# A change to a kernel

A Trainium2 kernel in Tile for eight cores. Each change is traced through the code before it is run; then its result is given, and at the end why.

## The inputs

From the reference program:

~~~python
kernel_name = 'mk_hybrid_d1_jaxref_r8_5f1b7d'
~~~

The reference program's inputs, by name, type and shape, before any split over the cores:

~~~text
L0_attn_a_x: bfloat16 [8, 512, 128]
L0_attn_a_w_qkv: bfloat16 [128, 384]
L0_attn_a_b_qkv: bfloat16 [384]
L0_attn_a_w_out: bfloat16 [128, 128]
L0_attn_a_b_out: bfloat16 [128]
L0_attn_a_ln_g: bfloat16 [128]
L0_attn_a_ln_b: bfloat16 [128]
L0_attn_b_Wq: bfloat16 [128, 128]
L0_attn_b_Wk: bfloat16 [128, 128]
L0_attn_b_Wv: bfloat16 [128, 128]
L0_attn_b_Wo: bfloat16 [128, 128]
L0_ffn_Wr: bfloat16 [8, 128]
L0_ffn_br: bfloat16 [8]
L0_ffn_W1: bfloat16 [8, 512, 128]
L0_ffn_b1: bfloat16 [8, 512]
L0_ffn_W2: bfloat16 [8, 128, 512]
L0_ffn_b2: bfloat16 [8, 128]
L0_ffn_ln_w: bfloat16 [128]
L0_ffn_ln_b: bfloat16 [128]
~~~

## The kernel

This version passes the check below.

~~~python
import numpy as np
import ml_dtypes
import concourse.bass as bass
import concourse.tile as tile
from concourse import mybir
F = mybir.dt.float32
B = mybir.dt.bfloat16
R = mybir.dt.float32r
ACT = mybir.ActivationFunctionType
ALU = mybir.AluOpType
AX = mybir.AxisListType
def input_shard_spec():
    return {"L0_attn_a_x": (("core_a", "core_b", "hbm"), None, None)}
def _consts():
    ident = np.eye(128, dtype=np.float32)
    cent = ident - 1.0 / 128.0
    blk = np.full((128, 128), -1e30, np.float32)
    for h in range(16):
        blk[8 * h:8 * h + 8, 8 * h:8 * h + 8] = 0.0
    caus = np.where(np.arange(128)[:, None] > np.arange(128)[None, :], -1e30, 0.0).astype(np.float32)
    fold = ident.copy()
    fold[:, 127] = -1.0
    fold[127, :] = 0.0
    rows = np.zeros((128, 3), np.float32)
    r = np.arange(128) % 32
    rows[:, 0] = (r == 24)
    rows[:, 1] = np.where((r >= 16) & (r < 24), -1.0, np.where(r == 24, 1.0, 0.0))
    rows[:, 2] = np.where((r >= 8) & (r < 16), -1.0, 0.0)
    return np.concatenate([ident, fold.T, caus, cent, blk, fold, rows, -ident[:, 0:8]], axis=1).astype(ml_dtypes.bfloat16)
def kernel(tc, ins, outs):
    nc = tc.nc
    V, A, G, T, S = nc.vector, nc.scalar, nc.gpsimd, nc.tensor, nc.sync
    I = {k[3:]: v for k, v in ins.items()}
    cb_d = nc.inline_tensor(_consts(), name="cb_np")
    with tc.sbuf_pool(name="per", bufs=1) as P, tc.sbuf_pool(name="wk", bufs=2) as W, \
            tc.psum_pool(name="big", bufs=2) as PB, tc.psum_pool(name="ac", bufs=1) as PA, tc.psum_pool(name="sm", bufs=1) as PS, \
            tc.psum_pool(name="half", bufs=2) as PY:
        def per(name, shape, dt):
            return P.tile(shape, dt, name=name)
        def view(t, shape):
            n = int(np.prod(shape[1:]))
            v = t[0:shape[0], 0:n]
            if len(shape) == 3:
                v = v.rearrange("p (a b) -> p a b", b=shape[2])
            return v
        def sm(shape, dt=F):
            return view(PS.tile([128, 512 if dt == F else 1024], dt, name="sm", tag="sm"), shape)
        def acc(shape):
            return view(PA.tile([128, 512], F, name="acc", tag="acc"), shape)
        def big(shape):
            return view(PB.tile([128, 1024], F, name="big", tag="big"), shape)
        def half(shape):
            return view(PY.tile([128, 512], F, name="half", tag="half"), shape)
        x = per("x", [128, 4, 128], B)
        cb = per("cb", [128, 779], B)
        wqkv = per("wqkv", [128, 384], B)
        gb = per("gb", [128, 2], B)
        brow = per("brow", [1, 512], B)
        wout = per("wout", [128, 128], B)
        w1n = per("w1n", [128, 32, 128], B)
        w1t = per("w1t", [128, 32, 128], B)
        w2t = per("w2t", [128, 4, 8, 128], B)
        wrn = per("wrn", [8, 128], B)
        brr = per("brr", [128, 8], B)
        b2p = per("b2p", [128, 128], B)
        lnwb = per("lnwb", [128, 2, 128], B)
        bw = per("bw", [128, 4, 128], B)
        row = lambda ap: ap.rearrange("(a d) -> a d", a=1)
        col = lambda ap: ap.rearrange("(p a) -> p a", a=1)
        zb = per("zb", [128, 512], B)
        G.memset(zb[:], 0.0)
        G.memset(brr[:], 0.0)
        G.memset(b2p[:], 0.0)
        S.dma_start(out=x[:], in_=I["attn_a_x"][0].rearrange("(h p b) d -> p h b d", p=128, b=2))
        A.dma_start(out=cb[:], in_=cb_d[:, :])
        A.dma_start(out=wqkv[:], in_=I["attn_a_w_qkv"][:, :])
        S.dma_start(out=gb[:, 0:1], in_=col(I["attn_a_ln_g"]))
        S.dma_start(out=gb[:, 1:2], in_=col(I["attn_a_ln_b"]))
        S.dma_start(out=brow[:, 0:384], in_=row(I["attn_a_b_qkv"]))
        S.dma_start(out=wout[:], in_=I["attn_a_w_out"][:, :])
        S.dma_start(out=brow[:, 384:512], in_=row(I["attn_a_b_out"]))
        S.dma_start_transpose(out=w1n[:].rearrange("p a b -> p (a b)"), in_=I["ffn_W1"].rearrange("e f d -> (e f) d"))
        S.dma_start(out=w1t[127:128, :, :], in_=I["ffn_b1"].rearrange("e (c p) -> (e c) p", p=128).unsqueeze(0))
        S.dma_start(out=wrn[:], in_=I["ffn_Wr"][:, :])
        S.dma_start(out=brr[127:128, :], in_=row(I["ffn_br"]))
        S.dma_start_transpose(out=w2t[:].rearrange("p c e h -> p c (e h)"), in_=I["ffn_W2"].rearrange("e h f -> (e h) f"))
        S.dma_start(out=b2p[0:8, :], in_=I["ffn_b2"][:, :])
        S.dma_start(out=lnwb[:, 0, :], in_=row(I["ffn_ln_w"]).broadcast_to([128, 128]))
        S.dma_start(out=lnwb[:, 1, :], in_=row(I["ffn_ln_b"]).broadcast_to([128, 128]))
        for i, n in enumerate(("Wq", "Wk", "Wv", "Wo")):
            S.dma_start(out=bw[:, i, :], in_=I["attn_b_" + n][:, :])
        identb, unfoldb, causb = cb[:, 0:128], cb[:, 128:256], cb[:, 256:384]
        centb, blkb, foldb = cb[:, 384:512], cb[:, 512:640], cb[:, 640:768]
        ident = per("ident", [128, 128], F)
        foldr = per("foldr", [128, 128], R)
        rows = per("rows", [128, 3], F)
        ones_row = per("ones_row", [1, 128], B)
        mhalf = per("mhalf", [128, 8], F)
        dum = per("dum", [128, 8], F)
        cwpad = per("cwpad", [128, 4, 128], B)
        vx = per("vx", [128, 4, 16, 9], B)
        wqP = per("wqP", [128, 512], R)
        wkP = per("wkP", [128, 512], R)
        wvt = per("wvt", [128, 128], R)
        wot = per("wot", [128, 128], B)
        wrt = per("wrt", [128, 8], R)
        xhb = [per("xhb%d" % h, [128, 256], B) for h in range(2)]
        xhr = [per("xhr%d" % h, [128, 256], R) for h in range(2)]
        xaT = per("xaT", [128, 512], R)
        kp = per("kp", [128, 4, 512], B)
        qs = per("qs", [128, 4, 512], B)
        x1 = per("x1", [128, 4, 128], F)
        x2 = [per("x2%d" % h, [128, 2, 128], F) for h in range(2)]
        x3 = [per("x3%d" % h, [128, 2, 128], F) for h in range(2)]
        x4 = [per("x4%d" % h, [128, 2, 128], B) for h in range(2)]
        every = [per("every%d" % h, [128, 8, 256], B) for h in range(2)]
        E = mybir.EngineType
        def rsqrt(out, in_):
            G.tensor_tensor(out=out, in0=in_, in1=mhalf[:, 0:in_.shape[1]], op=ALU.pow)
        class Stats:
            def __init__(self, blocks, eps, nm):
                n = len(blocks)
                st = W.tile([128, n, 6], F, name="st_" + nm, tag="st")
                self.ag = ag = W.tile([128, n, 2], F, name="ag_" + nm, tag="ag")
                ve = W.tile([128, n], F, name="ve_" + nm, tag="ve")
                self.rs = W.tile([128, n], F, name="rs_" + nm, tag="rs")
                for i, b in enumerate(blocks):
                    V.bn_stats(out=st[:, i, :], in_=b)
                for i in range(n):
                    V.bn_aggr(out=ag[:, i, :], in_=st[:, i, :])
                V.tensor_scalar(out=ve[:], in0=ag[:, :, 1], scalar1=eps, scalar2=None, op0=ALU.add)
                rsqrt(self.rs[:], ve[:])
        class Norm:
            def __init__(self, nm, xs):
                self.nm, self.xs = nm, xs
            def a(self):
                self.s = Stats([self.xs[:, b, :] for b in range(2)], 1e-5, self.nm)
            def b(self):
                self.xh = W.tile([128, 2, 128], F, name="xh_" + self.nm, tag="xh")
                for b in range(2):
                    V.tensor_scalar(out=self.xh[:, b, :], in0=self.xs[:, b, :], scalar1=self.s.ag[:, b, 0:1], scalar2=self.s.rs[:, b:b + 1],
                                    op0=ALU.subtract, op1=ALU.mult)
            def c(self):
                self.xp = sm([128, 256])
                for b in range(2):
                    T.transpose(self.xp[:, 128 * b:128 * b + 128], self.xh[:, b, :], ident[:])
        with tc.manual_schedule(engines={E.PE, E.Activation, E.DVE, E.Pool}):
            V.memset(mhalf[:], -0.5)
            V.memset(ones_row[:], 1.0)
            A.activation(dum[:], mhalf[:], ACT.Exp)
            for h in range(2):
                V.tensor_scalar(out=xhr[h][96:128, :], in0=zb[96:128, 0:256], scalar1=1.0, scalar2=None, op0=ALU.add)
                G.memset(xhb[h][96:128, :], 1.0)
            G.memset(cwpad[:], 0.0)
            wu = big([128, 1024])
            for k in range(8):
                T.matmul(wu[:, 512 * (k % 2):512 * (k % 2) + 512], lhsT=zb[:, 0:128], rhs=zb[:], start=True, stop=True)
            st = per("st_x", [128, 4, 6], F)
            ag = per("ag_x", [128, 4, 2], F)
            for b in range(4):
                V.bn_stats(out=st[:, b, :], in_=x[:, b, :])
            for b in range(4):
                V.bn_aggr(out=ag[:, b, :], in_=st[:, b, :])
            v2 = per("v2", [128, 8], F)
            V.tensor_scalar(out=v2[:, 0:4], in0=ag[:, :, 1], scalar1=1.0 + 1e-5, scalar2=1e-10, op0=ALU.mult, op1=ALU.add)
            r2 = per("r2", [128, 8], F)
            rsqrt(r2[:, 0:4], v2[:, 0:4])
            V.tensor_scalar(out=v2[:, 4:8], in0=ag[:, :, 1], scalar1=1e-5, scalar2=None, op0=ALU.add)
            rsqrt(r2[:, 4:8], v2[:, 4:8])
            xTp = sm([128, 512], B)
            for b in range(4):
                T.transpose(xTp[:, 128 * b:128 * b + 128], x[:, b, :], identb)
            xT = per("xT", [128, 512], B)
            gf = per("gf", [128, 2], F)
            V.tensor_copy(gf[:], gb[:])
            gc = per("gc", [128, 128], F)
            V.tensor_scalar(out=gc[:], in0=centb, scalar1=gf[:, 0:1], scalar2=None, op0=ALU.mult)
            wf = per("wf", [128, 384], F)
            A.copy(wf[:], wqkv[:])
            kvp = big([128, 2, 512])
            T.matmul(kvp[:, 0, 0:256], lhsT=gc[:], rhs=wf[:, 128:384], start=True, stop=True)
            cbp = kvp[:, 1, 0:256]
            T.matmul(cbp, lhsT=gb[:, 1:2].broadcast_to([128, 128]), rhs=wqkv[:, 128:384], start=True, stop=False)
            T.matmul(cbp, lhsT=ones_row[:], rhs=brow[:, 128:384], start=False, stop=True)
            A.copy(xT[:], xTp)
            wkv = per("wkv", [128, 2, 256], B)
            A.copy(wkv[:, 0, :], kvp[:, 0, 0:256])
            V.tensor_tensor(out=wkv[:, 1, :], in0=kvp[:, 0, 0:256], in1=wkv[:, 0, :], op=ALU.subtract)
            ckv = per("ckv", [128, 256], F)
            A.copy(ckv[:], cbp)
            aqp = sm([128, 129])
            T.matmul(aqp[:, 0:128], lhsT=wf[:, 0:128], rhs=gc[:], start=True, stop=True)
            T.matmul(aqp[:, 128:129], lhsT=wqkv[:, 0:128], rhs=gb[:, 1:2], start=True, stop=False)
            T.matmul(aqp[:, 128:129], lhsT=brow[:, 0:128], rhs=ones_row[:, 0:1], start=False, stop=True)
            aq = per("aq", [128, 130], F)
            A.copy(aq[:, 0:129], aqp)
            woutf = per("woutf", [128, 128], F)
            A.copy(woutf[:], wout[:])
            V.tensor_copy(ident[:], identb)
            kv = per("kv", [128, 4, 256], F)
            kvb = big([128, 4, 256])
            for k in range(2):
                for b in range(4):
                    T.matmul(kvb[:, b, :], lhsT=xT[:, 128 * b:128 * b + 128], rhs=wkv[:, k, :], start=k == 0 and b % 2 == 0, stop=k == 1, skip_group_check=True)
            for b in range(4):
                V.scalar_tensor_tensor(out=kv[:, b, :], in0=kvb[:, b, :], scalar=r2[:, b:b + 1], in1=ckv[:], op0=ALU.mult, op1=ALU.add)
            ktv = acc([128, 128])
            for b in range(4):
                T.matmul(ktv, lhsT=kv[:, b, 0:128], rhs=kv[:, b, 128:256], start=b == 0, stop=b == 3)
            def w1_prep(q):
                wp = big([128, 8, 128])
                for k in range(2):
                    T.matmul(wp[:, 4 * k:4 * k + 4, :], lhsT=unfoldb, rhs=w1n[:, 8 * q + 4 * k:8 * q + 4 * k + 4, :], start=True, stop=True)
                A.copy(w1t[0:127, 8 * q:8 * q + 8, :], wp[0:127])
            w1_prep(0)
            w1_prep(1)
            sk = per("sk", [128, 128], F)
            V.tensor_tensor(out=sk[:], in0=ktv, in1=blkb, op=ALU.add)
            nmx = per("nmx", [128, 3], F)
            V.tensor_reduce(out=nmx[:, 0:1], in_=sk[:], axis=AX.X, op=ALU.max, negate=True)
            xx = per("xx", [128, 4, 128], F)
            for b in range(2):
                V.tensor_scalar(out=xx[:, b, :], in0=x[:, b, :], scalar1=ag[:, b, 0:1], scalar2=r2[:, 4 + b:5 + b], op0=ALU.subtract, op1=ALU.mult)
            G.tensor_tensor(out=xx[:, 0:2], in0=xx[:, 0:2], in1=x[:, 0:2], op=ALU.add)
            A.activation(sk[:], sk[:], ACT.Exp, bias=nmx[:, 0:1], accum_out=nmx[:, 1:2])
            V.reciprocal(nmx[:, 2:3], nmx[:, 1:2])
            V.tensor_scalar(out=sk[:], in0=sk[:], scalar1=nmx[:, 2:3], scalar2=None, op0=ALU.mult)
            w1_prep(2)
            atp = sm([128, 129])
            T.matmul(atp, lhsT=sk[:], rhs=aq[:, 0:129], start=True, stop=True)
            for b in range(2, 4):
                V.tensor_scalar(out=xx[:, b, :], in0=x[:, b, :], scalar1=ag[:, b, 0:1], scalar2=r2[:, 4 + b:5 + b], op0=ALU.subtract, op1=ALU.mult)
            G.tensor_tensor(out=xx[:, 2:4], in0=xx[:, 2:4], in1=x[:, 2:4], op=ALU.add)
            at = per("at", [128, 129], F)
            V.tensor_copy(at[:], atp)
            mcp = big([128, 2, 512])
            mp, cyp = mcp[:, 0, 0:128], mcp[:, 1, 0:128]
            T.matmul(mp, lhsT=at[:, 0:128], rhs=woutf[:], start=True, stop=True)
            T.matmul(cyp, lhsT=at[:, 128:129].broadcast_to([128, 128]), rhs=woutf[:], start=True, stop=False)
            T.matmul(cyp, lhsT=ones_row[:], rhs=brow[:, 384:512], start=False, stop=True)
            mh = per("mh", [128, 2, 128], B)
            A.copy(mh[:, 0, :], mp)
            V.tensor_tensor(out=mh[:, 1, :], in0=mp, in1=mh[:, 0, :], op=ALU.subtract)
            cy = per("cy", [128, 128], F)
            A.copy(cy[:], cyp)
            ypp = sm([128, 4, 128])
            for b in range(4):
                for k in range(2):
                    T.matmul(ypp[:, b, :], lhsT=xT[:, 128 * b:128 * b + 128], rhs=mh[:, k, :], start=k == 0, stop=k == 1)
            wrp = acc([128, 8])
            T.matmul(wrp, lhsT=wrn[:], rhs=identb[0:8, 0:8], start=True, stop=False)
            T.matmul(wrp, lhsT=wrn[:, 127:128].broadcast_to([8, 128]), rhs=cb[0:8, 771:779], start=False, stop=False)
            T.matmul(wrp, lhsT=identb, rhs=brr[:], start=False, stop=True)
            w1_prep(3)
            hv = lambda t, h: t[:, 2 * h:2 * h + 2, :]
            cyb = cy[:].unsqueeze(1).broadcast_to([128, 2, 128])
            G.tensor_tensor(out=xx[:, 0:2], in0=xx[:, 0:2], in1=cyb, op=ALU.add)
            V.tensor_tensor(out=xx[:, 2:4], in0=xx[:, 2:4], in1=cyb, op=ALU.add)
            class FFN:
                def __init__(f, nm, hf, xs):
                    f.nm, f.hf, f.xs = nm, hf, xs
                    f.n = Norm(nm, xs)
                def evac_b(f, on_act=False):
                    (A.copy if on_act else V.tensor_copy)(xhb[f.hf][0:127, :], f.n.xp[0:127, :])
                def evac_r(f, on_act=False):
                    (A.copy if on_act else V.tensor_copy)(xhr[f.hf][0:127, :], f.n.xp[0:127, :])
                def router_a(f):
                    f.xb = W.tile([128, 2, 128], F, name="xb_" + f.nm, tag="xb")
                    G.tensor_tensor(out=f.xb[:], in0=f.xs, in1=lnwb[:, 1, :].unsqueeze(1).broadcast_to([128, 2, 128]), op=ALU.add)
                    f.lgp = sm([128, 2, 8])
                    for b in range(2):
                        T.matmul(f.lgp[:, b, :], lhsT=xhr[f.hf][:, 128 * b:128 * b + 128], rhs=wrt[:], start=True, stop=True)
                def router_b(f):
                    f.lg = W.tile([128, 2, 8], F, name="lg_" + f.nm, tag="lg")
                    f.mx = W.tile([128, 2, 8], F, name="mx_" + f.nm, tag="mx")
                    f.dd = W.tile([128, 3, 2], F, name="dd_" + f.nm, tag="dd")
                    f.cwa = W.tile([128, 2, 2, 8], F, name="cwa_" + f.nm, tag="cwa")
                    V.tensor_copy(f.lg[:], f.lgp)
                    for b in range(2):
                        V.max(out=f.mx[:, b, :], in_=f.lg[:, b, :])
                    V.tensor_tensor(out=f.dd[:, 0, :], in0=f.mx[:, :, 0], in1=f.mx[:, :, 1], op=ALU.subtract)
                    for k in range(2):
                        V.tensor_tensor(out=f.cwa[:, k], in0=f.lg[:], in1=f.mx[:, :, k:k + 1].broadcast_to([128, 2, 8]), op=ALU.is_ge)
                def router_c(f):
                    A.activation(f.dd[:, 1, :], f.dd[:, 0, :], ACT.Tanh, scale=0.5)
                    V.tensor_scalar(out=f.dd[:, 2, :], in0=f.dd[:, 1, :], scalar1=-0.5, scalar2=0.5, op0=ALU.mult, op1=ALU.add)
                    f.cw = W.tile([128, 2, 8], F, name="cw_" + f.nm, tag="cw")
                    for k in range(2):
                        V.tensor_tensor(out=f.cwa[:, k], in0=f.cwa[:, k], in1=f.dd[:, 1 + k, :].unsqueeze(2).broadcast_to([128, 2, 8]), op=ALU.mult)
                    V.tensor_tensor(out=f.cw[:], in0=f.cwa[:, 0], in1=f.cwa[:, 1], op=ALU.add)
                    V.tensor_copy(cwpad[:, 2 * f.hf:2 * f.hf + 2, 0:8], f.cw[:])
                def router_d(f):
                    ctp = sm([128, 256], B)
                    for b in range(2):
                        T.transpose(ctp[:, 128 * b:128 * b + 128], cwpad[:, 2 * f.hf + b, :], identb)
                    f.ct = W.tile([128, 256], B, name="ct_" + f.nm, tag="ct")
                    V.tensor_copy(f.ct[:], ctp)
                def zinit(f):
                    f.z = acc([128, 256])
                    for b in range(2):
                        o = f.z[:, 128 * b:128 * b + 128]
                        T.matmul(o, lhsT=xhr[f.hf][:, 128 * b:128 * b + 128], rhs=foldr[:], start=b == 0, stop=False, skip_group_check=True)
                        T.matmul(o, lhsT=f.ct[:, 128 * b:128 * b + 128], rhs=b2p[:], start=False, stop=False, skip_group_check=True)
                def up(f, e):
                    h = big([128, 4, 256])
                    for c in range(4):
                        T.matmul(h[:, c, :], lhsT=w1t[:, 4 * e + c, :], rhs=xhb[f.hf][:], start=True, stop=True)
                    g = W.tile([128, 4, 256], B, name="g", tag="g", bufs=3)
                    A.activation(g[:], h, ACT.Gelu)
                    return g
                def down(f, e, g):
                    y = half([128, 2, 128])
                    for b in range(2):
                        for c in range(4):
                            T.matmul(y[:, b, :], lhsT=g[:, c, 128 * b:128 * b + 128], rhs=w2t[:, c, e, :], start=c == 0, stop=c == 3)
                    ym = W.tile([128, 2, 128], B, name="ym", tag="ym", bufs=5)
                    V.tensor_tensor(out=ym[:], in0=y, in1=f.cw[:, :, e:e + 1].broadcast_to([128, 2, 128]), op=ALU.mult)
                    def zacc():
                        T.matmul(f.z, lhsT=identb, rhs=ym[:].rearrange("p a b -> p (a b)"), start=False, stop=e == 7, skip_group_check=True)
                    return zacc
                def tail_a(f):
                    f.s = Stats([f.z[:, 128 * b:128 * b + 128] for b in range(2)], 1e-12, f.nm + "z")
                    f.zt = W.tile([128, 2, 128], F, name="zt_" + f.nm, tag="zt")
                    for b in range(2):
                        V.scalar_tensor_tensor(out=f.zt[:, b, :], in0=f.z[:, 128 * b:128 * b + 128], scalar=f.s.ag[:, b, 0:1], in1=lnwb[:, 0, :],
                                               op0=ALU.subtract, op1=ALU.mult)
                def tail_b(f, xo):
                    for b in range(2):
                        V.scalar_tensor_tensor(out=xo[:, b, :], in0=f.zt[:, b, :], scalar=f.s.rs[:, b:b + 1], in1=f.xb[:, b, :], op0=ALU.mult, op1=ALU.add)
            def ffn_pair(fs, first, hooks):
                us = [(f, e) for f in fs for e in range(8)]
                gs, pend = {}, []
                def up(i):
                    if i < 16:
                        f, e = us[i]
                        gs[i] = f.up(e)
                up(0)
                up(1)
                for st in first:
                    st()
                for i, (f, e) in enumerate(us):
                    z = f.down(e, gs.pop(i))
                    if e == 3:
                        f.zinit()
                    if e == 0 or e >= 3:
                        for p in pend:
                            p()
                        pend = []
                    pend.append(z)
                    up(i + 2)
                    for st in hooks.get(i, ()):
                        st()
                for p in pend:
                    p()
            class Prep(Norm):
                def __init__(self, hf, xs):
                    super().__init__("b%d" % hf, xs)
                    self.hf = hf
                    self.hs = slice(256 * hf, 256 * hf + 256)
                def d(self):
                    V.tensor_copy(xaT[:, self.hs].rearrange("d (p b) -> d b p", b=2), self.xp.rearrange("d (b p) -> d b p", b=2))
                def strips(self, is_k, g0, gn, ps, on_act):
                    w, dst, c = (wkP, kp, 1) if is_k else (wqP, qs, 2)
                    pp = ps([128, 4, 256])[:, 0:gn] if ps is big else ps([128, gn, 256])
                    for k in range(gn):
                        T.matmul(pp[:, k, :], lhsT=w[:, 128 * (g0 + k):128 * (g0 + k) + 128], rhs=xaT[:, self.hs], start=True, stop=True)
                    hi = W.tile([128, 4, 256], B, name="hi", tag="hi", bufs=3)
                    (A.copy if on_act else V.tensor_copy)(hi[:, 0:gn], pp)
                    V.scalar_tensor_tensor(out=dst[:, g0:g0 + gn, self.hs], in0=hi[:, 0:gn], scalar=rows[:, c:c + 1], in1=pp, op0=ALU.mult, op1=ALU.add)
                def vals(self):
                    vp = sm([128, 2, 128])
                    for b in range(2):
                        blk = 2 * self.hf + b
                        T.matmul(vp[:, b, :], lhsT=xaT[:, 128 * blk:128 * blk + 128], rhs=wvt[:], start=True, stop=True)
                    for b in range(2):
                        A.copy(vx[:, 2 * self.hf + b, :, 0:8], vp[:, b, :].rearrange("p (h r) -> p h r", r=8))
            nu = [0]
            class Attn:
                def __init__(self, hf):
                    self.hf = hf
                def start(self):
                    self.pvt = acc([128, 288])
                    T.matmul(self.pvt, lhsT=zb[:, 0:128], rhs=zb[:, 0:288], start=True, stop=False, skip_group_check=True)
                def unit(self, blk, i):
                    nj = blk + 1
                    n = 128 * nj
                    gn = (4, 2, 1, 1)[blk]
                    g0, s0 = gn * (i // 2), 2 * (i % 2)
                    b = blk % 2
                    qb = slice(128 * blk, 128 * blk + 128)
                    nu[0] += 1
                    joint = nu[0] % 3 != 0
                    if joint:
                        t = PB.tile([128, 2, 512], F, name="big", tag="big")[:, :, 0:gn * n].rearrange("p s (g k) -> p s g k", g=gn)
                        o = [t[:, 0], t[:, 1]]
                    else:
                        o = [half([128, gn, n]), half([128, gn, n])]
                    for u in range(2):
                        T.matmul(o[u][:, :, 128 * blk:n], lhsT=causb, rhs=identb.unsqueeze(1).broadcast_to([128, gn, 128]), start=True, stop=False, skip_group_check=True)
                    for k in range(gn):
                        for u in range(2):
                            s = s0 + u
                            T.matmul(o[u][:, k, :], lhsT=qs[32 * s:32 * s + 24, g0 + k, qb], rhs=kp[32 * s:32 * s + 24, g0 + k, 0:n],
                                     start=False, stop=k == gn - 1, skip_group_check=True)
                    mn = W.tile([128, 2, 4], F, name="mn", tag="mn", bufs=6)
                    if joint:
                        V.tensor_reduce(out=mn[:, :, 0:gn], in_=t, axis=AX.X, op=ALU.max, negate=True)
                    else:
                        for u in range(2):
                            V.tensor_reduce(out=mn[:, u, 0:gn], in_=o[u], axis=AX.X, op=ALU.max, negate=True)
                    pt = W.tile([128, 1024], B, name="pt", tag="pt", bufs=6)
                    ptT = W.tile([128, 8, 128], B, name="ptT", tag="ptT", bufs=7)
                    pv = pt[:, 0:2 * gn * n].rearrange("p (s g k) -> p s g k", s=2, g=gn)
                    for u in range(2):
                        for k in range(gn):
                            A.activation(pv[:, u, k, :], o[u][:, k, :], ACT.Exp, bias=mn[:, u, k:k + 1])
                    S.dma_start_transpose(out=ptT[:, 0:2 * gn * nj, :], in_=pt[:, 0:2 * gn * n])
                    def prod():
                        for u in range(2):
                            for k in range(gn):
                                hh = 4 * (g0 + k) + s0 + u
                                for j in range(nj):
                                    T.matmul(self.pvt[:, 144 * b + 9 * hh:144 * b + 9 * hh + 9], lhsT=ptT[:, (u * gn + k) * nj + j, :], rhs=vx[:, j, hh, :],
                                             start=False, stop=False, skip_group_check=True)
                    return prod
                def e1(self):
                    pv3 = self.pvt.rearrange("p (h r) -> p h r", r=9)
                    rc = W.tile([128, 32], F, name="rc", tag="rc")
                    V.reciprocal(rc[:], pv3[:, :, 8])
                    self.ob = W.tile([128, 2, 128], B, name="ob", tag="ob")
                    V.tensor_tensor(out=self.ob[:].rearrange("p a (h r) -> p (a h) r", r=8), in0=pv3[:, :, 0:8], in1=rc[:].unsqueeze(2).broadcast_to([128, 32, 8]), op=ALU.mult)
                def e2(self):
                    self.otp = sm([128, 256], B)
                    for b in range(2):
                        T.transpose(self.otp[:, 128 * b:128 * b + 128], self.ob[:, b, :], identb)
                def e3(self):
                    self.ot = W.tile([128, 256], B, name="ot", tag="ot")
                    V.tensor_copy(self.ot[:], self.otp)
                def e4(self):
                    ov = self.ot[:].rearrange("d (p b) -> d b p", b=2)
                    self.yp = sm([128, 2, 128])
                    for b in range(2):
                        T.matmul(self.yp[:, b, :], lhsT=ov[:, b, :], rhs=wot[:], start=True, stop=True)
                def e5(self):
                    V.tensor_tensor(out=x3[self.hf][:], in0=self.yp, in1=x2[self.hf][:], op=ALU.add)
            def fill(n):
                o = big([128, 1024])
                for k in range(n):
                    T.matmul(o[:, 512 * (k % 2):512 * (k % 2) + 512], lhsT=identb, rhs=w1t[:, 0:4, :], start=True, stop=True)
            def attn_w_prep():
                bwp = sm([128, 512], B)
                for i in range(4):
                    T.transpose(bwp[:, 128 * i:128 * i + 128], bw[:, i, :], identb)
                for w, c, k in ((wqP, 0, float(8 ** -0.5)), (wkP, 128, 1.0)):
                    V.tensor_scalar(out=w[:].rearrange("p (h t r) -> p h t r", t=4, r=8)[:, :, 0:3, :],
                                    in0=bwp[:, c:c + 128].rearrange("p (h r) -> p h r", r=8).unsqueeze(2).broadcast_to([128, 16, 3, 8]),
                                    scalar1=k, scalar2=None, op0=ALU.mult)
                V.tensor_copy(wvt[:], bwp[:, 256:384])
                V.tensor_copy(wot[:], bwp[:, 384:512])
            def send(h):
                with tc.collective(replica_groups=[list(range(8))], shared_outs=[every[h][:]], sems=1) as cc:
                    (recv,) = cc.sems
                    cc.remote_dma_broadcast_einops(every[h][:], x4[h][:].rearrange("p a b -> p (a b)"), remote_sem=recv, repeat="R p f -> S p R f")
                    cc.wait_inc(recv, 16, acquire=[every[h][:]])
                S.dma_start(out=outs[0].rearrange("r (h p b) d -> h p r (b d)", p=128, b=2)[h], in_=every[h][:])
            f0, f1 = FFN("f0", 0, hv(x1, 0)), FFN("f1", 1, hv(x1, 1))
            for b in range(2):
                V.scalar_tensor_tensor(out=x1[:, b, :], in0=ypp[:, b, :], scalar=r2[:, b:b + 1], in1=xx[:, b, :], op0=ALU.mult, op1=ALU.add)
            f0.n.a()
            for b in range(2, 4):
                V.scalar_tensor_tensor(out=x1[:, b, :], in0=ypp[:, b, :], scalar=r2[:, b:b + 1], in1=xx[:, b, :], op0=ALU.mult, op1=ALU.add)
            V.tensor_copy(wrt[:], wrp)
            f0.n.b()
            f1.n.a()
            f0.n.c()
            f0.evac_b(True)
            f0.evac_r(True)
            V.tensor_copy(foldr[:], foldb)
            f1.n.b()
            def consts():
                V.tensor_scalar(out=wqP[:], in0=zb[:], scalar1=1.0, scalar2=None, op0=ALU.mult)
                V.tensor_scalar(out=wkP[:], in0=zb[:], scalar1=1.0, scalar2=None, op0=ALU.mult)
                V.tensor_copy(rows[:], cb[:, 768:771])
                V.memset(vx[:], 1.0)
            p0, p1 = Prep(0, x2[0]), Prep(1, x2[1])
            ffn_pair([f0, f1], [f0.router_a, f0.router_b, f0.router_c], {
                0: [f1.n.c, f1.evac_b, f1.evac_r],
                1: [f0.router_d],
                2: [f1.router_a],
                3: [f1.router_b, consts],
                4: [attn_w_prep],
                5: [f1.router_c],
                6: [f1.router_d],
                8: [f0.tail_a],
                9: [lambda: f0.tail_b(x2[0]), p0.a],
                10: [p0.b],
                11: [p0.c, p0.d],
                12: [lambda: p0.strips(True, 0, 2, sm, False)],
                13: [lambda: p0.strips(False, 0, 2, sm, False)],
                14: [lambda: p0.strips(True, 2, 2, sm, False)],
                15: [lambda: p0.strips(False, 2, 2, sm, False)],
            })
            a0, a1 = Attn(0), Attn(1)
            g0, g1 = FFN("g0", 0, x3[0][:]), FFN("g1", 1, x3[1][:])
            prods = []
            def U(blk, i):
                prods.append((a0 if blk < 2 else a1).unit(blk, i))
                if len(prods) > 5:
                    prods.pop(0)()
            def pop(n):
                for _ in range(min(n, len(prods))):
                    prods.pop(0)()
            def flush():
                while prods:
                    prods.pop(0)()
            f1.tail_a()
            p0.vals()
            U(0, 0)
            f1.tail_b(x2[1])
            p1.a()
            U(0, 1)
            a0.start()
            p1.b()
            U(1, 0)
            p1.c()
            p1.d()
            U(1, 1)
            p1.strips(True, 0, 4, big, True)
            U(1, 2)
            p1.strips(False, 0, 4, big, True)
            U(1, 3)
            p1.vals()
            U(2, 0)
            U(2, 1)
            U(2, 2)
            U(2, 3)
            U(2, 4)
            a0.e1()
            a1.start()
            U(2, 5)
            a0.e2()
            a0.e3()
            U(2, 6)
            a0.e4()
            a0.e5()
            U(2, 7)
            g0.n.a()
            U(3, 0)
            g0.n.b()
            U(3, 1)
            g0.n.c()
            U(3, 2)
            g0.evac_b()
            g0.evac_r()
            U(3, 3)
            g0.router_a()
            U(3, 4)
            g0.router_b()
            for i in range(5, 8):
                U(3, i)
            ffn_pair([g0, g1], [g0.router_c, lambda: pop(2)], {
                0: [lambda: pop(2), g0.router_d],
                1: [flush, a1.e1],
                2: [a1.e2, a1.e3],
                3: [a1.e4, a1.e5, g1.n.a],
                4: [g1.n.b],
                5: [g1.n.c, g1.evac_b],
                6: [g1.evac_r, g1.router_a, g1.router_b],
                7: [g1.router_c],
                8: [g1.router_d],
                9: [g0.tail_a],
                10: [lambda: g0.tail_b(x4[0][:]), lambda: send(0)],
            })
            g1.tail_a()
            g1.tail_b(x4[1][:])
            send(1)
~~~

## The check

Each version is built for the chip and then run in the instruction-level simulator with its race detector on. The run must end, and the outputs must be finite and agree with the reference within bounds. A version can fail by a data race, a semaphore race, a deadlock, NaN or inf, wrong values, a read of memory that it has not written, or a refusal by the build. The simulator fills memory that was never written with NaN and refuses most reads of bytes that still belong to an earlier tile. Tile gives a tile its slot at its first write; tiles of one tag take their slots in the order in which the code first writes them, while other ready work may be reordered; a deadlock over slots is found when the kernel is built.

## Change 1, to the kernel above

~~~diff
--- before.py
+++ after.py
@@ -135,10 +135,10 @@
                 self.nm, self.xs = nm, xs
             def a(self):
                 self.s = Stats([self.xs[:, b, :] for b in range(2)], 1e-5, self.nm)
-            def b(self):
+            def b(self, eng=V):
                 self.xh = W.tile([128, 2, 128], F, name="xh_" + self.nm, tag="xh")
                 for b in range(2):
-                    V.tensor_scalar(out=self.xh[:, b, :], in0=self.xs[:, b, :], scalar1=self.s.ag[:, b, 0:1], scalar2=self.s.rs[:, b:b + 1],
+                    eng.tensor_scalar(out=self.xh[:, b, :], in0=self.xs[:, b, :], scalar1=self.s.ag[:, b, 0:1], scalar2=self.s.rs[:, b:b + 1],
                                     op0=ALU.subtract, op1=ALU.mult)
             def c(self):
                 self.xp = sm([128, 256])
@@ -313,13 +313,17 @@
                     for b in range(2):
                         for c in range(4):
                             T.matmul(y[:, b, :], lhsT=g[:, c, 128 * b:128 * b + 128], rhs=w2t[:, c, e, :], start=c == 0, stop=c == 3)
-                    ym = W.tile([128, 2, 128], B, name="ym", tag="ym", bufs=5)
+                    ym = W.tile([128, 2, 128], B, name="ym", tag="ym", bufs=6)
                     V.tensor_tensor(out=ym[:], in0=y, in1=f.cw[:, :, e:e + 1].broadcast_to([128, 2, 128]), op=ALU.mult)
                     def zacc():
                         T.matmul(f.z, lhsT=identb, rhs=ym[:].rearrange("p a b -> p (a b)"), start=False, stop=e == 7, skip_group_check=True)
                     return zacc
                 def tail_a(f):
+                    f.tail_s()
+                    f.tail_z()
+                def tail_s(f):
                     f.s = Stats([f.z[:, 128 * b:128 * b + 128] for b in range(2)], 1e-12, f.nm + "z")
+                def tail_z(f):
                     f.zt = W.tile([128, 2, 128], F, name="zt_" + f.nm, tag="zt")
                     for b in range(2):
                         V.scalar_tensor_tensor(out=f.zt[:, b, :], in0=f.z[:, 128 * b:128 * b + 128], scalar=f.s.ag[:, b, 0:1], in1=lnwb[:, 0, :],
@@ -335,14 +339,14 @@
                         f, e = us[i]
                         gs[i] = f.up(e)
                 up(0)
-                up(1)
                 for st in first:
                     st()
+                up(1)
                 for i, (f, e) in enumerate(us):
                     z = f.down(e, gs.pop(i))
-                    if e == 3:
+                    if e == 4:
                         f.zinit()
-                    if e == 0 or e >= 3:
+                    if e == 0 or e >= 4:
                         for p in pend:
                             p()
                         pend = []
@@ -361,7 +365,7 @@
                     V.tensor_copy(xaT[:, self.hs].rearrange("d (p b) -> d b p", b=2), self.xp.rearrange("d (b p) -> d b p", b=2))
                 def strips(self, is_k, g0, gn, ps, on_act):
                     w, dst, c = (wkP, kp, 1) if is_k else (wqP, qs, 2)
-                    pp = ps([128, 4, 256])[:, 0:gn] if ps is big else ps([128, gn, 256])
+                    pp = ps([128, gn, 256])
                     for k in range(gn):
                         T.matmul(pp[:, k, :], lhsT=w[:, 128 * (g0 + k):128 * (g0 + k) + 128], rhs=xaT[:, self.hs], start=True, stop=True)
                     hi = W.tile([128, 4, 256], B, name="hi", tag="hi", bufs=3)
@@ -444,9 +448,9 @@
                 def e5(self):
                     V.tensor_tensor(out=x3[self.hf][:], in0=self.yp, in1=x2[self.hf][:], op=ALU.add)
             def fill(n):
-                o = big([128, 1024])
+                o = sm([128, 512])
                 for k in range(n):
-                    T.matmul(o[:, 512 * (k % 2):512 * (k % 2) + 512], lhsT=identb, rhs=w1t[:, 0:4, :], start=True, stop=True)
+                    T.matmul(o, lhsT=identb, rhs=w1n[:, 0:4, :], start=True, stop=True)
             def attn_w_prep():
                 bwp = sm([128, 512], B)
                 for i in range(4):
@@ -484,21 +488,21 @@
                 V.memset(vx[:], 1.0)
             p0, p1 = Prep(0, x2[0]), Prep(1, x2[1])
             ffn_pair([f0, f1], [f0.router_a, f0.router_b, f0.router_c], {
-                0: [f1.n.c, f1.evac_b, f1.evac_r],
+                0: [f1.n.c, f1.evac_b, lambda: f1.evac_r(True)],
                 1: [f0.router_d],
-                2: [f1.router_a],
-                3: [f1.router_b, consts],
-                4: [attn_w_prep],
-                5: [f1.router_c],
-                6: [f1.router_d],
+                2: [f1.router_a, f1.router_b],
+                3: [f1.router_c],
+                4: [consts],
+                5: [f1.router_d],
+                6: [attn_w_prep],
                 8: [f0.tail_a],
                 9: [lambda: f0.tail_b(x2[0]), p0.a],
-                10: [p0.b],
+                10: [lambda: p0.b(G)],
                 11: [p0.c, p0.d],
                 12: [lambda: p0.strips(True, 0, 2, sm, False)],
-                13: [lambda: p0.strips(False, 0, 2, sm, False)],
+                13: [lambda: p0.strips(False, 0, 2, sm, True)],
                 14: [lambda: p0.strips(True, 2, 2, sm, False)],
-                15: [lambda: p0.strips(False, 2, 2, sm, False)],
+                15: [lambda: p0.strips(False, 2, 2, half, True)],
             })
             a0, a1 = Attn(0), Attn(1)
             g0, g1 = FFN("g0", 0, x3[0][:]), FFN("g1", 1, x3[1][:])
@@ -558,18 +562,21 @@
             g0.router_b()
             for i in range(5, 8):
                 U(3, i)
-            ffn_pair([g0, g1], [g0.router_c, lambda: pop(2)], {
-                0: [lambda: pop(2), g0.router_d],
-                1: [flush, a1.e1],
+            g0.router_c()
+            pop(2)
+            fill(6)
+            ffn_pair([g0, g1], [lambda: pop(1)], {
+                0: [lambda: pop(1)],
+                1: [flush, a1.e1, g0.router_d],
                 2: [a1.e2, a1.e3],
                 3: [a1.e4, a1.e5, g1.n.a],
-                4: [g1.n.b],
-                5: [g1.n.c, g1.evac_b],
-                6: [g1.evac_r, g1.router_a, g1.router_b],
+                4: [lambda: g1.n.b(G)],
+                5: [g1.n.c, g1.evac_b, lambda: g1.evac_r(True)],
+                6: [g1.router_a, g1.router_b],
                 7: [g1.router_c],
-                8: [g1.router_d],
-                9: [g0.tail_a],
-                10: [lambda: g0.tail_b(x4[0][:]), lambda: send(0)],
+                9: [g0.tail_s, g1.router_d],
+                10: [g0.tail_z],
+                11: [lambda: g0.tail_b(x4[0][:]), lambda: send(0)],
             })
             g1.tail_a()
             g1.tail_b(x4[1][:])
~~~

### Trace

1. Hunks in order.
 - `Norm.b` takes `eng=V`; the engine writing `xh` becomes selectable.
 - `ym` goes from 5 to 6 slots.
 - `tail_a` splits into `tail_s` (stats) and `tail_z` (`zt`).
 - `ffn_pair`: `up(1)` moves behind `first`; `zinit` and the start of flushing move from e=3 to e=4.
 - `strips` takes `ps([128, gn, 256])` for every pool.
 - `fill` uses one `sm` bank and `w1n`.
 - First pair: hooks move, `f1.evac_r` goes to ScalarE, `p0.b` to GpSimd, the last two query strips copy on ScalarE, and the last one lives in `half`.
 - Second pair: `router_c`, `pop(2)` and `fill(6)` run before it; pops are redistributed, `g0.router_d` goes to hook 1, `g1.n.b` to GpSimd, and the tail spreads over hooks 9 to 11.

2. `b(self, eng=V)`: the default is evaluated in the class body, where `V` resolves from `kernel`. `Prep` inherits `b`; its `__init__` passes `nm` and `xs`. With `G`, the operands are `x2[0]` or `x3[1]`, `ag`, `rs` and `xh`, all SBUF fp32. No PSUM operand reaches GpSimd. `rs` comes from a GpSimd `pow` on the same partitions, so each core reads its own partitions, and the tile dependency is tracked besides. `ag` comes from VectorE through a tracked tile. The Trainium skill does not list pointer scalars per GpSimd opcode; nothing shown forbids them, so a small doubt about the build remains.

3. Does the wider pending window exhaust `ym`? Trip i=0 writes ym0, flushes nothing, and pend=[z0]. Trips 1, 2 and 3 leave pend=[z0..z3]. Trip 4 writes ym4 in `down` before the flush, so five tiles are live against six slots. It then runs `zinit` and z0..z3, leaving pend=[z4]. Trip 7 flushes z6. Trip 8 (e=0) writes ym8 and flushes z7. Trip 12 has ym8..ym12 live, again five. Trip 15 flushes z14 and the closing loop runs z15. There is no slot cycle.

4. Is the accumulation still right? `zinit` has `start=b == 0`, which clears the bank's bits; b=1 then overwrites its clear columns, the `ct` products add, and z0..z3 follow on the PE queue in order. z7 with `stop=e == 7` is issued in trip 8 before hook 8, so `f0.tail_a` reads a complete sum. For the g pair `tail_s` is in hook 9, also later. The closure binds its own `e` and `f`, so z7 flushed in trip 8 still adds to the first half's `z`.

5. `acc` has one slot. `f0.z` is first written in trip 4 and last read in hook 8; `f1.z` is first written in trip 12. In the second pair `a1.pvt` is last read by `a1.e1` in hook 1, `g0.z` begins in trip 4 and is last read by `tail_z` in hook 10, and `g1.z` begins in trip 12. Every last reader precedes the next first writer.

6. Do `ct` and `cw` exist in time? First pair: `f0.router_c` is in `first`, before `down(0)`; `f0.router_d` is in hook 1, before trip 4. `f1.router_b` in hook 2, `router_c` in 3 and `router_d` in 5 all precede trips 8 and 12. Second pair: `g0.router_c` is before the pair and `router_d` is in hook 1; `g1.router_c` is in hook 7 before trip 8, and `router_d` in hook 9 before trip 12. `cwpad` columns for one half are read by that half's old transpose long before being rewritten.

7. `sm` has one slot, so each tile's last reader must be coded before the next first write, unless its engine can reach it without the next tile. First pair: `xp`(f0), `lgp`, `xp`(f1) read by VectorE `evac_b` and ScalarE `evac_r` in hook 0, `ctp` in 1, `lgp` in 2 with its copy in the same hook, `ctp` in 5, `bwp` in 6, `xp`(p0) in 11, strips in 12, 13 and 14. In hook 0 ScalarE reaches `evac_r` after gelu 2, whose matmuls precede on PE. Second pair: g0's `lgp` is copied by `g0.router_b`; `fill` follows; `ctp` in 1, `otp` in 2, `yp` in 3, `xp` in 5, `lgp` in 6, `ctp` in 9. All are consumed in place.
 Could VectorE and ScalarE read `xp` in one bank together? The same-bank serialisation of two engines is Tile's work, and `evac_b` precedes `evac_r` in code.

8. `fill(6)`: `o` is 512 fp32, one bank; `rhs` is `w1n[:, 0:4, :]`, 4·128=512 columns, bf16 like `identb`. `w1n` is filled by the DMA transpose and already read by `w1_prep`. The tile is never read, as `wu` was not; its release follows its last matmul, so `ctp` takes the slot afterwards. The six writes share the PE queue, which completes matmuls in program order.

9. `up(1)` after `first`: PE runs up 0, `lgp`, up 1. ScalarE runs gelu 0, tanh, gelu 1. VectorE's `lg` copy waits only for `lgp`. In `g`, down(0) pops g0 before up(2), so at most three are live. `xhb[1]` is written in hook 0, or hook 5 for g, and up(8) is issued in trip 6. Both writes come first.

10. Strips: calls with `big` all have gn=4, filling 1024 columns; `sm` and `half` calls have gn=2, giving 512. In hook 15 the `half` tile follows y15; VectorE's ym14 and ym15 reads are earlier in its queue. `hi` is copied by ScalarE, then `scalar_tensor_tensor` reads `hi` from SBUF and `pp` from PSUM, one PSUM tensor. Later units allocate `half` only after that read in code.
 `consts` in hook 4 zeroes `wqP` and `wkP` and writes `rows`; `attn_w_prep` in 6 fills columns; the first strip is in 12. The order holds.

11. Stats slots: `st`, `ag`, `ve` and `rs` have two slots. `g0z` is allocated in hook 9, `rs` is last used by `tail_b` in hook 11, and `g1z` comes after the loop. In between no Stats is made. In the first pair `f0z` is finished in hook 9 before `p0.a`. `zt` and `xh` likewise alternate.

12. Pops: `U` leaves five. `pop(2)` leaves 3, `first` leaves 2, hook 0 leaves 1, and the flush in hook 1 leaves none before `a1.e1` reads `pvt`. `ptT` has seven slots and no new unit arises. `send(0)` follows `tail_b` in the same hook. The extra `ym` slot costs 512 bytes per partition.

13. Weighing: no fault followed to its end. The riskiest new access is GpSimd's `xh` write; it is closed by `self.xh = W.tile([128, 2, 128], F, ...)`, an SBUF tile whose PE reader comes one hook later in `c`. Next is the five-deep `ym` window, closed by `bufs=6`. The forecast is a pass, with the residual doubt on GpSimd's operand rules.

Verdict before the run: it passes the check (chance of passing: 90 in 100).

### Result

The version passed the check.

## Why change 1 passed

A near version deadlocked:

~~~text
concourse.bass_interp.DeadlockException: Deadlock detected!
Tile sm_435 (needed by I-436, InstMatmult from kernel.py::295) is waiting for a slot of tag 'sm' (without tag= or offset=, a tile's tag is its name) of pool 'sm' (bufs=1); all of that tag's slots are held by sm_413.
If the tiles on a line above must be live at the same time, raise bufs= for their tag or give some of them another tag.
Core 0, ins I-437, InstMatmult from kernel.py::295 deadlocked waiting for instruction I-436, InstMatmult from kernel.py::295 to start in instruction I-437
[cut]
~~~

From that version to this one:

~~~diff
--- before.py
+++ after.py
@@ -489,6 +489,6 @@
             p0, p1 = Prep(0, x2[0]), Prep(1, x2[1])
             ffn_pair([f0, f1], [f0.router_a, f0.router_b, f0.router_c], {
-                0: [f1.n.c, f1.evac_b],
-                1: [f0.router_d, f1.evac_r],
+                0: [f1.n.c, f1.evac_b, lambda: f1.evac_r(True)],
+                1: [f0.router_d],
                 2: [f1.router_a, f1.router_b],
                 3: [f1.router_c],
~~~

The place that the near version broke is the single slot of tag `sm`, made by `tc.psum_pool(name="sm", bufs=1)`. The rule, from the code and the message, is that the last reader of an `sm` tile must not queue behind work that needs the next `sm` tile.

Hook 0, `[f1.n.c, f1.evac_b, lambda: f1.evac_r(True)]`, puts both readers of f1's `xp` ahead of hook 1's `f0.router_d`, whose transposes take the slot for `ctp`.

The near version put `f1.evac_r` behind `f0.router_d` in hook 1, on VectorE by default. The transpose then waits for the slot of `xp`. `V.tensor_copy(f.ct[:], ctp)` waits for the transpose, and `f1.evac_r`, which would free `xp`, stands behind that copy in VectorE's order under `tc.manual_schedule`. That closes a circle.

The message says `sm_435` waits while `sm_413` holds the slot. The message names no Python variable, but line 295, counted in the printed kernel (no line above it moves), is the `T.transpose(ctp[...` of `router_d`, so `sm_435` is a `ctp`. The two versions differ only in where `f1.evac_r` stands and on which engine it runs, so it is the `ctp` of `f0.router_d`, and `sm_413`, the `sm` tile before it, is f1's `xp`.

In the kernel before the change hook 0 also held `f1.evac_r`, on VectorE. The passing version moves it to ScalarE but keeps its place before `f0.router_d`, and that place keeps the order safe.

On a chip. No chip run of this version is shown, and a pass in the simulator leaves that open.

The trace in hindsight. The forecast was right. Step 7 decided it: it states that each `sm` tile's last reader "must be coded before the next first write" and lists `xp`(f1) with both reads in hook 0, then `ctp` in hook 1. That is the order the near version broke, though step 13 ranked the GpSimd `xh` write and the `ym` window as riskier.

The recount agrees: five live `ym` tiles against six slots, pops 5, 3, 2, 1, 0, and 2·128·2 = 512 bytes for the added slot.

Step 2 left open whether GpSimd takes `tensor_scalar` with two pointer scalars; the pass settles that for the build and simulator only.

To carry over. When hooks are moved around a one-slot PSUM tag, list each tile's last reader with its engine, and check that it is not queued behind an instruction that waits for the tag's next tile.
